# A change to a kernel

A Trainium2 kernel in raw Bass. Each change is traced through the code before it is run; then its result is given, and at the end why.

## The inputs

From the reference program:

~~~python
kernel_name = 'mk_xattn_ffn_d1_seqx_r4_555d32'
~~~

The reference program's inputs, by name, type and shape:

~~~text
x: float32 [4, 512, 512]
ctx_512: float32 [4, 512, 128]
L0_xattn_Wq: float32 [128, 128]
L0_xattn_Wk: float32 [128, 128]
L0_xattn_gamma_raw: float32 []
L0_ffn_gate_w: float32 [8, 512]
L0_ffn_w1: float32 [8, 352, 512]
L0_ffn_w2: float32 [8, 512, 352]
L0_ffn_w3: float32 [8, 352, 512]
L0_ffn_sw1: float32 [352, 512]
L0_ffn_sw2: float32 [512, 352]
L0_ffn_sw3: float32 [352, 512]
L0_ffn_expert_bias: float32 [8]
~~~

## The kernel

This version passes the check below. Parts that the changes do not touch are left out, as marked.

~~~python
from contextlib import ExitStack
import concourse.bass as bass
from concourse import mybir
ALU = mybir.AluOpType
ACT = mybir.ActivationFunctionType
AX = mybir.AxisListType
F32 = mybir.dt.float32
BF16 = mybir.dt.bfloat16
U32 = mybir.dt.uint32
I32 = mybir.dt.int32
P = 128
NB = 4
N = 512
D = 512
DC = 128
TOK = NB * N
TB = N // P
NT = NB * TB
DK = D // P
E = 8
HID = 352
HC = [(c, min(P, HID - c)) for c in range(0, HID, P)]
NH = len(HC)
TOPK_ATT = int(N * 0.3)
ROUNDS = (TOPK_ATT - 1) // 8
SIM_SCALE = 1.0 / (32.0 ** 0.5 * 4.0)
EPS = 1e-5
NEG = -3.0e38
GUESS = (0.35, 0.52, 0.70)
COUNTS = 3
AIM = float(TOPK_ATT - 4)
LEAST, MOST = float(TOPK_ATT - 8), float(TOPK_ATT - 1)
SLOTS = 2
REGION = TOK + P
U = 4
NR = -(-(TOK * SLOTS // P + E - 1) // U) * U
IDLE = NR - TOK * SLOTS // P
ROWS = E * REGION + IDLE * P
def xattn_moe_kernel(nc, x, ctxT, wqT, wkT, gamma, gate_wT, w1T, w3T, w2T, sw1T, sw3T, sw2T, bias, out):
    xs_dram = nc.dram_tensor("xs_sorted", (ROWS, D), BF16, kind="Internal").ap()
    ro_dram = nc.dram_tensor("routed_out", (NR * P, D), BF16, kind="Internal").ap()
    with ExitStack() as ctx:
        def sb(name, shape, dt=F32):
            return ctx.enter_context(nc.sbuf_tensor(name, shape, dt))
        def sem(name):
            return ctx.enter_context(nc.semaphore(name))
        bank = [ctx.enter_context(nc.psum_tensor(f"bank{i}", [P, 512], F32)) for i in range(8)]
# ... lines 48 to 53 left out
        ew1 = sb("ew1", [P, E, DK * HID], BF16)
        ew3 = sb("ew3", [P, E, DK * HID], BF16)
        ew2 = sb("ew2", [P, E, NH * D], BF16)
        xr = sb("xr", [P, NT, D])
# ... lines 58 to 60 left out
        S = sb("S", [P, 2, TB, N])
        A = sb("A", [P, TB, N])
        y = sb("y", [P, TB, D])
        yT = sb("yT", [P, 2, DK, N])
        work = sb("work", [P, 2, N])
        junk = sb("junk", [P, TB, N], BF16)
        junka = sb("junka", [P, N], BF16)
        sil = sb("sil", [P, 2, N])
        hsh = sb("hsh", [P, NH, N])
        xs = sb("xs", [P, 2, SLOTS, D], BF16)
        zrow = sb("zrow", [P, D], BF16)
        ident = sb("ident", [P, P])
        identb = sb("identb", [P, P], BF16)
        before = sb("before", [P, P], BF16)
# ... lines 75 to 77 left out
        ebase = sb("ebase", [P, E])
# ... lines 79 to 102 left out
        over = sb("over", [P, 2, TB], U32)
# ... lines 104 to 115 left out
        sc = sb("sc", [P, TB, E])
        scb = sb("scb", [P, TB, E])
        top = sb("top", [P, TB, 8])
        topi = sb("topi", [P, TB, 8], U32)
        topf = sb("topf", [P, TB, SLOTS])
        oh = sb("oh", [P, SLOTS, NT, E])
        shift = sb("shift", [P, E])
        outf = sb("outf", [P, SLOTS, NT])
        outu = sb("outu", [P, SLOTS, NT], U32)
        tmp8 = sb("tmp8", [P, SLOTS, TB, E])
        gate = sb("gate", [P, SLOTS, TB])
        Mb = sb("Mb", [P, TB, E], BF16)
        pos = sb("pos", [P, TB, E])
        posf = sb("posf", [P, SLOTS, NT])
        posu = sb("posu", [P, NT, SLOTS], U32)
        carry = sb("carry", [P, E])
        padf = sb("padf", [P, E])
# ... lines 133 to 135 left out
        ntl = sb("ntl", [P, E])
        cumm = sb("cumm", [P, E, E])
        cum = sb("cum", [P, E])
# ... lines 139 to 141 left out
        cprev = sb("cprev", [1, NR])
        ete = sb("ete", [1, NR])
        rowf = sb("rowf", [1, NR])
        etab = sb("etab", [1, NR], I32)
        rowtab = sb("rowtab", [1, NR], I32)
        def bf(v, shape_from, **kw):
            return v.bitcast(BF16).rearrange(shape_from, **kw)
        xin = bf(S[:, 0, 0:2, :].rearrange("p a n -> p (a n)"), "p (u d) -> p u d", u=U)
        osb = bf(S[:, 0, 2:4, :].rearrange("p a n -> p (a n)"), "p (u d) -> p u d", u=U)
        gb = bf(S[:, 1, 0:2, :].rearrange("p a n -> p (a n)"), "p (u k d) -> p u k d", u=2, k=SLOTS)
        xT = bf(S[:, 1, 2, :], "p (u c t) -> p u c t", u=2, c=DK)
        rsil = A[:, 0:2, 0:HID]
        rh = bf(A[:, 2, 0:NH * P], "p (u h) -> p u h", u=2)
# ... lines 155 to 162 left out
        consts = sem("consts")
# ... lines 164 to 193 left out
        sel_done = sem("sel_done")
        rank_mm = sem("rank_mm")
        pos_done = sem("pos_done")
        xs_done = sem("xs_done")
        scat = [sem(f"scat{i}") for i in range(2 * SLOTS)]
        zero_set = sem("zero_set")
        idle_zeroed = sem("idle_zeroed")
        pad_idx = sem("pad_idx")
        pad_out = sem("pad_out")
        tables = sem("tables")
        out_rows = sem("out_rows")
        g_mm = sem("g_mm")
        u_mm = sem("u_mm")
        sil_done = sem("sil_done")
        hsh_done = sem("hsh_done")
        so_mm = sem("so_mm")
        so_add = sem("so_add")
        xin_in = [sem(f"xin_in{i}") for i in range(U)]
        rx_mm = sem("rx_mm")
        rx_sb = sem("rx_sb")
        rg_mm = sem("rg_mm")
# ... lines 215 to 219 left out
        ro_mm = sem("ro_mm")
        ro_sb = sem("ro_sb")
        ro_out = [sem(f"ro_out{i}") for i in range(U)]
        got = [sem(f"got{i}") for i in range(2)]
        comb = sem("comb")
        stored = sem("stored")
        dve_step = sem("dve_step")
        block = ctx.enter_context(nc.Block())
        x_v = x.rearrange("(t p) d -> p t d", p=P)
        out_v = out.rearrange("(t p) d -> p t d", p=P)
        @block.sync
        def _(sp):
            sp.dma_start(wq[:, :], wqT).then_inc(qkw_in, 16)
            sp.dma_start(wk[:, :], wkT).then_inc(qkw_in, 16)
            sp.dma_start(hT[:, 0, :], ctxT[:, 0:N]).then_inc(ctx_in[0], 16)
            sp.dma_start(xr[:, 0:TB, :], x_v[:, 0:TB, :]).then_inc(x_in[0], 16)
            sp.dma_start(gam[:, 0:1], gamma.to_broadcast([P, 1])).then_inc(small_in, 16)
            sp.dma_start(biasb[:, :], bias.to_broadcast([P, E])).then_inc(small_in, 16)
            sp.dma_start(gw[:, :, :], gate_wT).then_inc(small_in, 16)
            sp.dma_start(hT[:, 1, :], ctxT[:, N:2 * N]).then_inc(ctx_in[1], 16)
            sp.dma_start(xr[:, TB:2 * TB, :], x_v[:, TB:2 * TB, :]).then_inc(x_in[1], 16)
            sp.dma_start(sw1[:, :, :], sw1T).then_inc(shared_in, 16)
            sp.dma_start(sw3[:, :, :], sw3T).then_inc(shared_in, 16)
            for c, (h0, hn) in enumerate(HC):
                sp.dma_start(sw2[0:hn, c, :], sw2T[h0:h0 + hn, :]).then_inc(shared_in, 16)
            for b in range(2, NB):
                sp.wait_ge(qk_mm, 2 * (b - 1))
                sp.dma_start(hT[:, b % 2, :], ctxT[:, b * N:(b + 1) * N]).then_inc(ctx_in[b], 16)
                sp.dma_start(xr[:, b * TB:(b + 1) * TB, :], x_v[:, b * TB:(b + 1) * TB, :]).then_inc(x_in[b], 16)
            sp.wait_ge(tables, 1)
            for s in scat:
                sp.wait_ge(s, 16 * NT // 2)
            sp.wait_ge(pad_out, 16 * E)
            sp.wait_ge(idle_zeroed, 16)
            def load(t, u):
                row = sp.value_load(rowtab[0:1, bass.ds(t, 1)], min_val=0, max_val=ROWS - P)
                sp.dma_start(xin[:, u, :], xs_dram[bass.ds(row, P), :]).then_inc(xin_in[u], 16)
            for u in range(U):
                load(u, u)
            with sp.Fori(1, NR // U) as it:
                for u in range(U):
                    sp.wait_ge(rx_mm, it * U + (u + 1 - U))
                    load(it * U + u, u)
            for g in range(NT):
                sp.wait_ge(comb, g + 1)
                sp.dma_start(out_v[:, g, :], xr[:, g, :]).then_inc(stored, 16)
            sp.wait_ge(stored, 16 * NT)
        @block.gpsimd
        def _(pool):
            g_ = nc.gpsimd
            g_.memset(ident[:, :], 0.0).then_inc(const_base, 1)
            g_.memset(before[:, :], 1.0).then_inc(const_base, 1)
            g_.memset(tri8[:, :, :], 1.0).then_inc(const_base, 1)
            g_.memset(zrow[:, :], 0.0).then_inc(zero_set, 1)
            g_.memset(onesb[:, :], 1.0).then_inc(consts, 1)
            g_.memset(mhalf[:, :], -0.5).then_inc(consts, 1)
            g_.memset(half[:, :], 0.5).then_inc(consts, 1)
            g_.memset(onef[:, :], 1.0).then_inc(consts, 1)
            g_.iota(iota8[:, :], [[1, E]], base=0, channel_multiplier=0,
                    allow_small_or_imprecise_dtypes=True).then_inc(consts, 1)
            g_.iota(iotap[:, :], [[0, 1]], base=0, channel_multiplier=1,
                    allow_small_or_imprecise_dtypes=True).then_inc(consts, 1)
            g_.iota(ebase[:, :], [[REGION, E]], base=0, channel_multiplier=0,
                    allow_small_or_imprecise_dtypes=True).then_inc(consts, 1)
            g_.iota(k128[:, :], [[P, TOK // P]], base=0, channel_multiplier=0,
                    allow_small_or_imprecise_dtypes=True).then_inc(consts, 1)
# ... lines 286 to 288 left out
            g_.affine_select(out=ident[:, :], in_=ident[:, :], compare_op=ALU.not_equal, fill=1.0,
                             base=0, pattern=[[-1, P]], channel_multiplier=1).then_inc(consts, 1)
            g_.affine_select(out=before[:, :], in_=before[:, :], compare_op=ALU.is_gt, fill=0.0,
                             base=0, pattern=[[1, P]], channel_multiplier=-1).then_inc(consts, 1)
            g_.affine_select(out=tri8[:, :, :], in_=tri8[:, :, :], compare_op=ALU.is_ge, fill=0.0,
                             base=0, pattern=[[1, E], [-1, E]], channel_multiplier=0).then_inc(consts, 1)
            pool.wait_ge(zero_set, 1)
            pool.dma_start(xs_dram[E * REGION:ROWS, :].rearrange("(t p) d -> p t d", p=P),
                           zrow[:, :].rearrange("p (t d) -> p t d", t=1).to_broadcast([P, IDLE, D])
                           ).then_inc(idle_zeroed, 16)
            def deviation(b):
                pool.wait_ge(var_s, b + 1)
                g_.tensor_tensor(sds[:, :], mvs[:, :, 1], half[:, :], ALU.pow).then_inc(std_s, 1)
            def inverse1(b):
                pool.wait_ge(var1, b + 1)
                g_.tensor_tensor(rs[:, :], ve[:, :], mhalf[:, :], ALU.pow).then_inc(rstd1, 1)
            def inverse2(b):
                pool.wait_ge(var2, b + 1)
                g_.tensor_tensor(rs2[:, :], ve2[:, :], mhalf[:, :], ALU.pow).then_inc(rstd2, 1)
# ... lines 308 to 314 left out
            for b in range(NB):
# ... lines 316 to 318 left out
                if b + 1 < NB:
                    deviation(b + 1)
                    inverse1(b + 1)
                pool.wait_ge(pos_done, b + 1)
                for i in range(TB):
                    g = b * TB + i
                    for k in range(SLOTS):
                        pool.wait_ge(xs_done, g * SLOTS + k + 1)
                        g_.indirect_dma_start(
                            xs_dram, bass.IndirectOffsetOnAxis(posu[:, g, k:k + 1], 0),
                            xs[:, g % 2, k, :], None).then_inc(scat[g % 2 * SLOTS + k], 16)
            pool.wait_ge(pad_idx, 1)
            for e in range(E):
                g_.indirect_dma_start(xs_dram, bass.IndirectOffsetOnAxis(padu[:, e:e + 1], 0),
                                      zrow[:, :], None).then_inc(pad_out, 16)
            pool.wait_ge(tables, 1)
            with pool.Fori(0, NR // U) as it:
                for u in range(U):
                    pool.wait_ge(ro_sb, it * U + (u + 1))
                    pool.dma_start(ro_dram[bass.ds((it * U + u) * P, P), :], osb[:, u, :]).then_inc(ro_out[u], 16)
            for s in ro_out:
                pool.wait_ge(s, 16 * (NR // U))
            pool.wait_ge(out_rows, 1)
            for g in range(NT):
                if g >= 2:
                    pool.wait_ge(comb, g - 1)
                for k in range(SLOTS):
                    g_.indirect_dma_start(gb[:, g % 2, k, :], None, ro_dram,
                                          bass.IndirectOffsetOnAxis(outu[:, k, g:g + 1], 0)).then_inc(got[g % 2], 16)
        @block.scalar
        def _(act):
            def qk_copy(b):
                for j, (dst, n) in enumerate(((qT, 0), (kT, 1))):
                    act.wait_ge(qk_mm, 2 * b + j + 1)
                    nc.scalar.copy(dst[:, :], bank[n][:, :]).then_inc(qk_sb, 1)
# ... lines 354 to 401 left out
            def scaled(b):
                act.wait_ge(gates, b + 1)
                for i in range(TB):
                    g = b * TB + i
                    for k in range(SLOTS):
                        if g >= 2:
                            act.wait_ge(scat[g % 2 * SLOTS + k], 16 * (g // 2))
                        nc.scalar.activation(xs[:, g % 2, k, :], y[:, i, :], ACT.Copy,
                                             scale=gate[:, k, i:i + 1]).then_inc(xs_done, 1)
            def silu_shared(b, c):
                n, hn = b * NH + c, HC[c][1]
                act.wait_ge(g_mm, n + 1)
                if n >= 2:
                    act.wait_ge(hsh_done, n - 1)
                nc.scalar.activation(sil[0:hn, n % 2, :], bank[4][0:hn, :], ACT.Silu).then_inc(sil_done, 1)
# ... lines 417 to 446 left out
            def silu_routed(t, u):
                act.wait_ge(rg_mm, t + 1)
                nc.scalar.activation(rsil[:, u % 2, :], bank[u % 2][:, 0:HID], ACT.Silu).then_inc(rs_done, 1)
            def out_routed(t, u):
                act.wait_ge(ro_mm, t + 1)
                nc.scalar.copy(osb[:, u % U, :], bank[6][:, :]).then_inc(ro_sb, 1)
            def step(it, u, first=False, second=False):
                t, v = it * U + u, (u - 1) % U
                if not first or u >= 2:
                    act.wait_ge(rh_done, t - 1)
                silu_routed(t, u)
                if first and u == 0:
                    return
                if u == 0 and not second:
                    act.wait_ge(ro_out[v], it * 16 - 16)
                elif u >= 1 and not first:
                    act.wait_ge(ro_out[v], it * 16)
                out_routed(t - 1, v)
# ... lines 465 to 474 left out
        def _(pe):
            def project(b):
                if b == 0:
                    pe.wait_ge(qkw_in, 32)
                pe.wait_ge(ctx_in[b], 16)
                for j, w in enumerate((wq, wk)):
                    if b >= 1:
                        pe.wait_ge(sim_sb, (b - 1) * TB + 3 + j)
                    nc.tensor.matmul(bank[j][:, :], w[:, :], hT[:, b % 2, :], start=True, stop=True).then_inc(qk_mm, 1)
            def similarity(b):
                pe.wait_ge(qk_sb, 2 * b + 2)
                for i in range(TB):
                    if i >= 2:
                        pe.wait_ge(sim_sb, b * TB + i - 1)
                    nc.tensor.matmul(bank[i % 2][:, :], qT[:, i * P:(i + 1) * P], kT[:, :],
                                     start=True, stop=True).then_inc(sim_mm, 1)
# ... lines 491 to 532 left out
            def shared_g(b, c):
                h0, hn = HC[c]
                n = b * NH + c
                if n == 0:
                    pe.wait_ge(shared_in, 16 * (2 + NH))
                if n >= 1:
                    pe.wait_ge(sil_done, n)
                if c == 0 and b >= 1:
                    pe.wait_ge(so_add, b * TB)
                for k in range(DK):
                    mm = nc.tensor.matmul(bank[4][0:hn, :], sw1[:, k, h0:h0 + hn], yT[:, b % 2, k, :],
                                          start=(k == 0), stop=(k == DK - 1))
                mm.then_inc(g_mm, 1)
            def shared_u(b, c):
                h0, hn = HC[c]
                n = b * NH + c
                if n >= 1:
                    pe.wait_ge(hsh_done, n)
                for k in range(DK):
                    mm = nc.tensor.matmul(bank[5][0:hn, :], sw3[:, k, h0:h0 + hn], yT[:, b % 2, k, :],
                                          start=(k == 0), stop=(k == DK - 1))
                mm.then_inc(u_mm, 1)
            def shared_out(b):
                pe.wait_ge(hsh_done, (b + 1) * NH)
                for i in range(TB):
                    if i >= 2:
                        pe.wait_ge(so_add, b * TB + i - 1)
                    for c, (h0, hn) in enumerate(HC):
                        mm = nc.tensor.matmul(bank[6 - 2 * (i % 2)][:, :], hsh[0:hn, c, i * P:(i + 1) * P],
                                              sw2[0:hn, c, :], start=(c == 0), stop=(c == NH - 1))
                    mm.then_inc(so_mm, 1)
            def flag_sum(b):
                pe.wait_ge(found_done, b + 1)
                nc.tensor.matmul(bank[7][0:1, 2 * TB * E + E:2 * TB * E + E + 1], found[:, :], onef[:, :],
                                 start=True, stop=True).then_inc(flag_mm, 1)
            project(0)
            pe.wait_ge(const_dve, 1)
            pe.wait_ge(consts, 12)
            similarity(0)
            project(1)
            similarity(1)
# ... lines 574 to 595 left out
                shared_g(NB - 1, c)
                shared_u(NB - 1, c)
            shared_out(NB - 1)
            def turn_x(t, u, turn):
                pe.wait_ge(xin_in[u], turn * 16 + 16)
                for c in range(DK):
                    mm = nc.tensor.transpose(bank[2 + u % 2][:, :].bitcast(BF16)[:, c * P:(c + 1) * P],
                                             xin[:, u, c * P:(c + 1) * P], identb[:, :])
                mm.then_inc(rx_mm, 1)
            def up(e, w, dst, u):
                for k in range(DK):
                    mm = nc.tensor.matmul(dst[:, 0:HID], xT[:, u % 2, k, :], w[:, e, k * HID:(k + 1) * HID],
                                          start=(k == 0), stop=(k == DK - 1))
                return mm
            def turn_h(u):
                for c in range(NH):
                    mm = nc.tensor.transpose(bank[7][:, :].bitcast(BF16)[:, c * P:(c + 1) * P],
                                             rh[:, u % 2, c * P:(c + 1) * P], identb[:, :])
                mm.then_inc(rt_mm, 1)
            def down(e):
                for c, (h0, hn) in enumerate(HC):
                    mm = nc.tensor.matmul(bank[6][:, :], rhT[0:hn, c, :], ew2[0:hn, e, c * D:(c + 1) * D],
                                          start=(c == 0), stop=(c == NH - 1))
                mm.then_inc(ro_mm, 1)
            def expert(t):
                return pe.value_load(etab[0:1, bass.ds(t, 1)], min_val=0, max_val=E - 1)
            def step(it, u, e1, e, first=False, last=False):
                t = it * U + u
                if not last:
                    if not first or u >= 1:
                        pe.wait_ge(rx_sb, t)
                    turn_x(t + 1, (u + 1) % U, it + (u + 1) // U)
                pe.wait_ge(rx_sb, t + 1)
                if not first or u >= 2:
                    pe.wait_ge(rs_done, t - 1)
                up(e, ew1, bank[u % 2], u).then_inc(rg_mm, 1)
                e2 = expert(t + 1) if u + 1 < U else None
                if not first or u >= 1:
                    pe.wait_ge(rh_done, t)
                    if not first or u >= 2:
                        pe.wait_ge(rt_sb, t - 1)
                    turn_h(u - 1)
                up(e, ew3, bank[4 + u % 2], u).then_inc(ru_mm, 1)
                if not first or u >= 1:
                    pe.wait_ge(rt_sb, t)
                    if not first or u >= 2:
                        pe.wait_ge(ro_sb, t - 1)
                    down(e1)
                return e2
            def turn(it, first=False, last=False):
                e1, e = None if first else expert(it * U - 1), expert(it * U)
                for u in range(U):
                    e1, e = e, step(it, u, e1, e, first=first, last=last and u == U - 1)
                return e1
            pe.wait_ge(tables, 1)
            pe.wait_ge(experts_in, 16 * E * (2 + NH))
            pe.wait_ge(const_dve, 2)
            pe.wait_ge(so_add, NT)
            turn_x(0, 0, 0)
            turn(0, first=True)
            with pe.Fori(1, NR // U - 1) as it:
                turn(it)
            e1 = turn(NR // U - 1, last=True)
            t = NR
            pe.wait_ge(rh_done, t)
            pe.wait_ge(rt_sb, t - 1)
            turn_h(U - 1)
            pe.wait_ge(rt_sb, t)
            pe.wait_ge(ro_sb, t - 1)
            down(e1)
        @block.vector
        def _(dve):
            steps = [0]
            def mark(ins):
                steps[0] += 1
                return ins.then_inc(dve_step, 1)
            def settle():
                dve.wait_ge(dve_step, steps[0])
# ... lines 674 to 818 left out
            def coefficients2(b):
                dve.wait_ge(rstd2, b + 1)
                v_.scalar_tensor_tensor(nm2[:, :], rs2[:, :], -1.0, mv2[:, :, 0], ALU.mult, ALU.mult).then_inc(coef2, 1)
            def route(b):
# ... lines 823 to 833 left out
                settle()
                io = iota8[:, :].rearrange("p (t e) -> p t e", t=1).to_broadcast([P, TB, E])
                for k in range(SLOTS):
                    mark(v_.tensor_tensor(oh[:, k, b * TB:(b + 1) * TB, :], io, topf[:, :, k:k + 1].to_broadcast([P, TB, E]), ALU.is_equal))
                settle()
                if b >= 1:
                    dve.wait_ge(xs_done, b * TB * SLOTS)
                v_.tensor_tensor(Mb[:, :, :], oh[:, 0, b * TB:(b + 1) * TB, :], oh[:, 1, b * TB:(b + 1) * TB, :], ALU.add).then_inc(sel_done, 1)
                for k in range(SLOTS):
                    mark(v_.tensor_tensor(tmp8[:, k, :, :], oh[:, k, b * TB:(b + 1) * TB, :], sc[:, :, :], ALU.mult))
                settle()
                v_.tensor_reduce(gate[:, :, :].rearrange("p k t -> p (k t)"),
                                 tmp8[:, :, :, :].rearrange("p k t e -> p (k t) e"), AX.X, ALU.add).then_inc(gates, 1)
            def place(b):
                dve.wait_ge(rank_mm, b + 1)
# ... lines 849 to 851 left out
                mark(v_.tensor_tensor(pos[:, :, :], bank[7][:, o:2 * o].rearrange("p (t e) -> p t e", e=E), cb, ALU.add))
                settle()
                for k in range(SLOTS):
                    mark(v_.tensor_tensor(tmp8[:, k, :, :], oh[:, k, b * TB:(b + 1) * TB, :], pos[:, :, :], ALU.mult))
                mark(v_.tensor_tensor(carry[:, :], carry[:, :], bank[7][:, 2 * o:2 * o + E], ALU.add))
                settle()
                mark(v_.tensor_reduce(posf[:, :, b * TB:(b + 1) * TB], tmp8[:, :, :, :], AX.X, ALU.add))
                settle()
                v_.tensor_copy(posu[:, b * TB:(b + 1) * TB, :].rearrange("p t k -> p k t"), posf[:, :, b * TB:(b + 1) * TB]).then_inc(pos_done, 1)
            def mult_shared(b, c):
                n, hn = b * NH + c, HC[c][1]
                dve.wait_ge(sil_done, n + 1)
                dve.wait_ge(u_mm, n + 1)
                if b >= 1:
                    dve.wait_ge(so_mm, b * TB)
                v_.tensor_tensor(hsh[0:hn, c, :], sil[0:hn, n % 2, :], bank[5][0:hn, :], ALU.mult).then_inc(hsh_done, 1)
            def add_shared(b, tiles=range(TB)):
                for i in tiles:
                    g = b * TB + i
                    dve.wait_ge(so_mm, g + 1)
                    v_.tensor_tensor(xr[:, g, :], xr[:, g, :], bank[6 - 2 * (i % 2)][:, :], ALU.add).then_inc(so_add, 1)
            def make_tables():
# ... lines 874 to 877 left out
                KT = TOK // P
# ... lines 879 to 897 left out
                settle()
                mark(v_.tensor_tensor(cprev[:, :], tnum[:, :], cprev[:, :], ALU.subtract))
                mark(v_.tensor_scalar(et[:, :], et[:, :], float(REGION), None, ALU.mult))
                mark(v_.tensor_copy(etab[:, :], ete[:, :]))
                settle()
                mark(v_.scalar_tensor_tensor(rowf[:, :], cprev[:, :], float(P), et[:, :], ALU.mult, ALU.add))
                settle()
                v_.tensor_copy(rowtab[:, :], rowf[:, :]).then_inc(tables, 1)
            def output_rows():
                mark(v_.tensor_tensor(shift[:, :], cum[:, :], ntl[:, :], ALU.subtract))
                settle()
                mark(v_.scalar_tensor_tensor(shift[:, :], shift[:, :], float(P), ebase[:, :], ALU.mult, ALU.subtract))
                settle()
                mark(v_.tensor_tensor(oh[:, :, :, :].rearrange("p k t e -> p (k t) e"),
                                      oh[:, :, :, :].rearrange("p k t e -> p (k t) e"),
                                      shift[:, :].rearrange("p (t e) -> p t e", t=1).to_broadcast([P, SLOTS * NT, E]), ALU.mult))
                settle()
                mark(v_.tensor_reduce(outf[:, :, :], oh[:, :, :, :], AX.X, ALU.add))
                settle()
                mark(v_.tensor_tensor(outf[:, :, :], outf[:, :, :], posf[:, :, :], ALU.add))
                settle()
                v_.tensor_copy(outu[:, :, :], outf[:, :, :]).then_inc(out_rows, 1)
            dve.wait_ge(gamma_sig, 1)
            mark(v_.tensor_scalar(gam[:, 2:3], gam[:, 1:2], -1.0, 1.0, ALU.mult, ALU.add))
            mark(v_.tensor_scalar(gam[:, 3:4], gam[:, 1:2], 0.5, None, ALU.mult))
            dve.wait_ge(consts, 12)
            mark(v_.tensor_copy(carry[:, :], ebase[:, :]))
            v_.tensor_copy(identb[:, :], ident[:, :]).then_inc(const_dve, 1)
            settle()
            search_start(0)
# ... lines 928 to 954 left out
            mult_shared(NB - 2, 2)
            add_shared(NB - 2)
            make_tables()
            output_rows()
            for c in range(NH):
                mult_shared(NB - 1, c)
            add_shared(NB - 1)
            def out_x(t, u):
                dve.wait_ge(rx_mm, t + 1)
                v_.tensor_copy(xT[:, u % 2, :, :].rearrange("p c t -> p (c t)"),
                               bank[2 + u % 2][:, :].bitcast(BF16)[:, 0:DK * P]).then_inc(rx_sb, 1)
            def out_h(t):
                dve.wait_ge(rt_mm, t + 1)
                v_.tensor_copy(rhT[:, :, :].rearrange("p c t -> p (c t)"),
                               bank[7][:, :].bitcast(BF16)[:, 0:NH * P]).then_inc(rt_sb, 1)
            def mult(t, u):
                dve.wait_ge(rs_done, t + 1)
                dve.wait_ge(ru_mm, t + 1)
                v_.tensor_tensor(rh[:, u % 2, 0:HID], rsil[:, u % 2, :], bank[4 + u % 2][:, 0:HID], ALU.mult).then_inc(rh_done, 1)
            def step(it, u, first=False, last=False):
                t = it * U + u
                if not last:
                    if not first or u >= 1:
                        dve.wait_ge(ru_mm, t)
                    out_x(t + 1, u + 1)
                if not first or u >= 1:
                    if not first or u >= 2:
                        dve.wait_ge(ro_mm, t - 1)
                    out_h(t - 1)
                if not first or u >= 2:
                    dve.wait_ge(rt_mm, t - 1)
                mult(t, u)
            dve.wait_ge(so_add, NT)
            v_.memset(A[:, 2, 0:NH * P], 0.0).then_inc(const_dve, 1)
            dve.wait_ge(const_dve, 2)
            out_x(0, 0)
            for u in range(U):
                step(0, u, first=True)
            with dve.Fori(1, NR // U - 1) as it:
                for u in range(U):
                    step(it, u)
            for u in range(U):
                step(NR // U - 1, u, last=(u == U - 1))
            dve.wait_ge(ro_mm, NR - 1)
            out_h(NR - 1)
            for g in range(NT):
                dve.wait_ge(got[g % 2], 32 * (g // 2 + 1))
                mark(v_.tensor_tensor(xr[:, g, :], xr[:, g, :], gb[:, g % 2, 0, :], ALU.add))
                settle()
                v_.tensor_tensor(xr[:, g, :], xr[:, g, :], gb[:, g % 2, 1, :], ALU.add).then_inc(comb, 1)
def kernel(x, ctx_512, L0_xattn_Wq, L0_xattn_Wk, L0_xattn_gamma_raw, L0_ffn_gate_w, L0_ffn_w1, L0_ffn_w2, L0_ffn_w3,
           L0_ffn_sw1, L0_ffn_sw2, L0_ffn_sw3, L0_ffn_expert_bias):
    import numpy as np
    import concourse.bacc as bacc
    from concourse.bass_utils import run_bass_kernel_spmd
    def up(w):
        return np.ascontiguousarray(np.asarray(w).T.reshape(DK, P, -1).transpose(1, 0, 2))
# ... lines 1012 to 1027 left out
    args = [nc.dram_tensor(name, a.shape, mybir.dt.from_np(a.dtype), kind="ExternalInput").ap()
            for name, a in arrays.items()]
    out = nc.dram_tensor("out", (TOK, D), F32, kind="ExternalOutput").ap()
# ... lines 1031 to 1034 left out
~~~

## The check

Each version is built for the chip and then run in the instruction-level simulator with its race detector on. The run must end, and the outputs must be finite and agree with the reference within bounds. A version can fail by a data race, a semaphore race, a deadlock, NaN or inf, wrong values, a read of memory that it has not written, or a refusal by the build. The simulator fills memory that was never written with NaN and refuses most reads of bytes that still belong to an earlier tile.

## Change 1, to the kernel above

~~~diff
--- before.py
+++ after.py
@@ -33,12 +33,15 @@
 SLOTS = 2
 REGION = TOK + P
 U = 4
-NR = -(-(TOK * SLOTS // P + E - 1) // U) * U
+V = 8
+ID = 2
+NR = -(-(TOK * SLOTS // P + E - 1) // V) * V
 IDLE = NR - TOK * SLOTS // P
 ROWS = E * REGION + IDLE * P
+NPAD = E + IDLE
 def xattn_moe_kernel(nc, x, ctxT, wqT, wkT, gamma, gate_wT, w1T, w3T, w2T, sw1T, sw3T, sw2T, bias, out):
-    xs_dram = nc.dram_tensor("xs_sorted", (ROWS, D), BF16, kind="Internal").ap()
-    ro_dram = nc.dram_tensor("routed_out", (NR * P, D), BF16, kind="Internal").ap()
+    xs_dram = nc.dram_tensor("xs_sorted", (ROWS, D + ID), BF16, kind="Internal").ap()
+    ro_dram = nc.dram_tensor("routed_out", (TOK * SLOTS + NPAD * P, D), BF16, kind="Internal").ap()
     with ExitStack() as ctx:
         def sb(name, shape, dt=F32):
             return ctx.enter_context(nc.sbuf_tensor(name, shape, dt))
@@ -67,8 +70,10 @@
         junka = sb("junka", [P, N], BF16)
         sil = sb("sil", [P, 2, N])
         hsh = sb("hsh", [P, NH, N])
-        xs = sb("xs", [P, 2, SLOTS, D], BF16)
-        zrow = sb("zrow", [P, D], BF16)
+        xs = sb("xs", [P, 2, SLOTS, D + ID], BF16)
+        zrow = sb("zrow", [P, D + ID * NPAD], BF16)
+        ids = sb("ids", [P, NT, SLOTS], U32)
+        rid = sb("rid", [P, V], U32)
         ident = sb("ident", [P, P])
         identb = sb("identb", [P, P], BF16)
         before = sb("before", [P, P], BF16)
@@ -118,15 +123,12 @@
         top = sb("top", [P, TB, 8])
         topi = sb("topi", [P, TB, 8], U32)
         topf = sb("topf", [P, TB, SLOTS])
-        oh = sb("oh", [P, SLOTS, NT, E])
-        shift = sb("shift", [P, E])
-        outf = sb("outf", [P, SLOTS, NT])
-        outu = sb("outu", [P, SLOTS, NT], U32)
+        oh = sb("oh", [P, SLOTS, TB, E])
         tmp8 = sb("tmp8", [P, SLOTS, TB, E])
         gate = sb("gate", [P, SLOTS, TB])
         Mb = sb("Mb", [P, TB, E], BF16)
         pos = sb("pos", [P, TB, E])
-        posf = sb("posf", [P, SLOTS, NT])
+        posf = sb("posf", [P, SLOTS, TB])
         posu = sb("posu", [P, NT, SLOTS], U32)
         carry = sb("carry", [P, E])
         padf = sb("padf", [P, E])
@@ -142,13 +144,17 @@
         cprev = sb("cprev", [1, NR])
         ete = sb("ete", [1, NR])
         rowf = sb("rowf", [1, NR])
-        etab = sb("etab", [1, NR], I32)
+        place8 = sb("place8", [1, V])
+        word = sb("word", [1, NR // V])
+        words = sb("words", [1, NR // V], I32)
         rowtab = sb("rowtab", [1, NR], I32)
         def bf(v, shape_from, **kw):
             return v.bitcast(BF16).rearrange(shape_from, **kw)
-        xin = bf(S[:, 0, 0:2, :].rearrange("p a n -> p (a n)"), "p (u d) -> p u d", u=U)
-        osb = bf(S[:, 0, 2:4, :].rearrange("p a n -> p (a n)"), "p (u d) -> p u d", u=U)
-        gb = bf(S[:, 1, 0:2, :].rearrange("p a n -> p (a n)"), "p (u k d) -> p u k d", u=2, k=SLOTS)
+        xin = S[:, 0, :, :].bitcast(BF16)[:, :, 0:D + ID]
+        osb = bf(S[:, 1, 0:2, :].rearrange("p a n -> p (a n)"), "p (u d) -> p u d", u=U)
+        back = [bf(yT[:, :, :, :].rearrange("p a c n -> p (a c n)"), "p (t k d) -> p t k d", t=NT // 2, k=SLOTS),
+                ew1[:, :, :].rearrange("p e n -> p (e n)")[:, 0:NT // 2 * SLOTS * D].rearrange(
+                    "p (t k d) -> p t k d", t=NT // 2, k=SLOTS)]
         xT = bf(S[:, 1, 2, :], "p (u c t) -> p u c t", u=2, c=DK)
         rsil = A[:, 0:2, 0:HID]
         rh = bf(A[:, 2, 0:NH * P], "p (u h) -> p u h", u=2)
@@ -197,11 +203,11 @@
         xs_done = sem("xs_done")
         scat = [sem(f"scat{i}") for i in range(2 * SLOTS)]
         zero_set = sem("zero_set")
+        id_set = sem("id_set")
         idle_zeroed = sem("idle_zeroed")
         pad_idx = sem("pad_idx")
         pad_out = sem("pad_out")
         tables = sem("tables")
-        out_rows = sem("out_rows")
         g_mm = sem("g_mm")
         u_mm = sem("u_mm")
         sil_done = sem("sil_done")
@@ -220,7 +226,8 @@
         ro_mm = sem("ro_mm")
         ro_sb = sem("ro_sb")
         ro_out = [sem(f"ro_out{i}") for i in range(U)]
-        got = [sem(f"got{i}") for i in range(2)]
+        back_in = [sem(f"back_in{i}") for i in range(NT // 2)]
+        sum_mm = sem("sum_mm")
         comb = sem("comb")
         stored = sem("stored")
         dve_step = sem("dve_step")
@@ -242,6 +249,10 @@
             sp.dma_start(sw3[:, :, :], sw3T).then_inc(shared_in, 16)
             for c, (h0, hn) in enumerate(HC):
                 sp.dma_start(sw2[0:hn, c, :], sw2T[h0:h0 + hn, :]).then_inc(shared_in, 16)
+            sp.wait_ge(zero_set, 3)
+            for j in range(IDLE):
+                r0, z0 = E * REGION + j * P, ID * (E + j)
+                sp.dma_start(xs_dram[r0:r0 + P, :], zrow[:, z0:z0 + D + ID]).then_inc(idle_zeroed, 16)
             for b in range(2, NB):
                 sp.wait_ge(qk_mm, 2 * (b - 1))
                 sp.dma_start(hT[:, b % 2, :], ctxT[:, b * N:(b + 1) * N]).then_inc(ctx_in[b], 16)
@@ -250,7 +261,7 @@
             for s in scat:
                 sp.wait_ge(s, 16 * NT // 2)
             sp.wait_ge(pad_out, 16 * E)
-            sp.wait_ge(idle_zeroed, 16)
+            sp.wait_ge(idle_zeroed, 16 * IDLE)
             def load(t, u):
                 row = sp.value_load(rowtab[0:1, bass.ds(t, 1)], min_val=0, max_val=ROWS - P)
                 sp.dma_start(xin[:, u, :], xs_dram[bass.ds(row, P), :]).then_inc(xin_in[u], 16)
@@ -258,22 +269,37 @@
                 load(u, u)
             with sp.Fori(1, NR // U) as it:
                 for u in range(U):
-                    sp.wait_ge(rx_mm, it * U + (u + 1 - U))
+                    sp.wait_ge(rx_sb, it * U + (u + 1 - U))
                     load(it * U + u, u)
-            for g in range(NT):
-                sp.wait_ge(comb, g + 1)
-                sp.dma_start(out_v[:, g, :], xr[:, g, :]).then_inc(stored, 16)
-            sp.wait_ge(stored, 16 * NT)
+            for s in ro_out:
+                sp.wait_ge(s, 16 * (NR // U))
+            ro_v = ro_dram[0:TOK * SLOTS, :].rearrange("(t p k) d -> p t k d", p=P, k=SLOTS)
+            for h in range(NT // 2):
+                g = 2 * h
+                if g == 0:
+                    sp.wait_ge(so_mm, NT)
+                if g == NT // 2:
+                    sp.wait_ge(rg_mm, NR)
+                sp.dma_start(back[g // (NT // 2)][:, g % (NT // 2):g % (NT // 2) + 2, :, :],
+                             ro_v[:, g:g + 2, :, :]).then_inc(back_in[h], 16)
+            for h in range(NT // 2):
+                sp.wait_ge(comb, 2 * h + 2)
+                sp.dma_start(out_v[:, 2 * h:2 * h + 2, :], xr[:, 2 * h:2 * h + 2, :]).then_inc(stored, 16)
+            sp.wait_ge(stored, 16 * NT // 2)
         @block.gpsimd
         def _(pool):
             g_ = nc.gpsimd
             g_.memset(ident[:, :], 0.0).then_inc(const_base, 1)
             g_.memset(before[:, :], 1.0).then_inc(const_base, 1)
             g_.memset(tri8[:, :, :], 1.0).then_inc(const_base, 1)
-            g_.memset(zrow[:, :], 0.0).then_inc(zero_set, 1)
+            g_.memset(zrow[:, 0:D], 0.0).then_inc(zero_set, 1)
+            g_.iota(zrow[:, D:D + ID * NPAD].bitcast(U32), [[P, NPAD]], base=TOK * SLOTS, channel_multiplier=1).then_inc(zero_set, 1)
+            g_.iota(ids[:, :, :], [[SLOTS * P, NT], [1, SLOTS]], base=0, channel_multiplier=SLOTS).then_inc(zero_set, 1)
             g_.memset(onesb[:, :], 1.0).then_inc(consts, 1)
             g_.memset(mhalf[:, :], -0.5).then_inc(consts, 1)
             g_.memset(half[:, :], 0.5).then_inc(consts, 1)
+            for u in range(V):
+                g_.memset(place8[:, u:u + 1], float(E ** u)).then_inc(consts, 1)
             g_.memset(onef[:, :], 1.0).then_inc(consts, 1)
             g_.iota(iota8[:, :], [[1, E]], base=0, channel_multiplier=0,
                     allow_small_or_imprecise_dtypes=True).then_inc(consts, 1)
@@ -292,10 +318,6 @@
                              base=0, pattern=[[1, P]], channel_multiplier=-1).then_inc(consts, 1)
             g_.affine_select(out=tri8[:, :, :], in_=tri8[:, :, :], compare_op=ALU.is_ge, fill=0.0,
                              base=0, pattern=[[1, E], [-1, E]], channel_multiplier=0).then_inc(consts, 1)
-            pool.wait_ge(zero_set, 1)
-            pool.dma_start(xs_dram[E * REGION:ROWS, :].rearrange("(t p) d -> p t d", p=P),
-                           zrow[:, :].rearrange("p (t d) -> p t d", t=1).to_broadcast([P, IDLE, D])
-                           ).then_inc(idle_zeroed, 16)
             def deviation(b):
                 pool.wait_ge(var_s, b + 1)
                 g_.tensor_tensor(sds[:, :], mvs[:, :, 1], half[:, :], ALU.pow).then_inc(std_s, 1)
@@ -324,27 +346,20 @@
                     g = b * TB + i
                     for k in range(SLOTS):
                         pool.wait_ge(xs_done, g * SLOTS + k + 1)
+                        g_.tensor_copy(xs[:, g % 2, k, D:D + ID].bitcast(U32), ids[:, g, k:k + 1]).then_inc(id_set, 1)
+                        pool.wait_ge(id_set, g * SLOTS + k + 1)
                         g_.indirect_dma_start(
                             xs_dram, bass.IndirectOffsetOnAxis(posu[:, g, k:k + 1], 0),
                             xs[:, g % 2, k, :], None).then_inc(scat[g % 2 * SLOTS + k], 16)
+            pool.wait_ge(zero_set, 3)
             pool.wait_ge(pad_idx, 1)
             for e in range(E):
                 g_.indirect_dma_start(xs_dram, bass.IndirectOffsetOnAxis(padu[:, e:e + 1], 0),
-                                      zrow[:, :], None).then_inc(pad_out, 16)
-            pool.wait_ge(tables, 1)
-            with pool.Fori(0, NR // U) as it:
-                for u in range(U):
-                    pool.wait_ge(ro_sb, it * U + (u + 1))
-                    pool.dma_start(ro_dram[bass.ds((it * U + u) * P, P), :], osb[:, u, :]).then_inc(ro_out[u], 16)
-            for s in ro_out:
-                pool.wait_ge(s, 16 * (NR // U))
-            pool.wait_ge(out_rows, 1)
-            for g in range(NT):
-                if g >= 2:
-                    pool.wait_ge(comb, g - 1)
-                for k in range(SLOTS):
-                    g_.indirect_dma_start(gb[:, g % 2, k, :], None, ro_dram,
-                                          bass.IndirectOffsetOnAxis(outu[:, k, g:g + 1], 0)).then_inc(got[g % 2], 16)
+                                      zrow[:, ID * e:ID * e + D + ID], None).then_inc(pad_out, 16)
+            for t in range(NR):
+                pool.wait_ge(ro_sb, t + 1)
+                g_.indirect_dma_start(ro_dram, bass.IndirectOffsetOnAxis(rid[:, t % V:t % V + 1], 0),
+                                      osb[:, t % U, :], None).then_inc(ro_out[t % U], 16)
         @block.scalar
         def _(act):
             def qk_copy(b):
@@ -406,7 +421,7 @@
                     for k in range(SLOTS):
                         if g >= 2:
                             act.wait_ge(scat[g % 2 * SLOTS + k], 16 * (g // 2))
-                        nc.scalar.activation(xs[:, g % 2, k, :], y[:, i, :], ACT.Copy,
+                        nc.scalar.activation(xs[:, g % 2, k, 0:D], y[:, i, :], ACT.Copy,
                                              scale=gate[:, k, i:i + 1]).then_inc(xs_done, 1)
             def silu_shared(b, c):
                 n, hn = b * NH + c, HC[c][1]
@@ -567,7 +582,7 @@
                                  start=True, stop=True).then_inc(flag_mm, 1)
             project(0)
             pe.wait_ge(const_dve, 1)
-            pe.wait_ge(consts, 12)
+            pe.wait_ge(consts, 12 + V)
             similarity(0)
             project(1)
             similarity(1)
@@ -596,11 +611,11 @@
                 shared_g(NB - 1, c)
                 shared_u(NB - 1, c)
             shared_out(NB - 1)
-            def turn_x(t, u, turn):
-                pe.wait_ge(xin_in[u], turn * 16 + 16)
+            def turn_x(it, u):
+                pe.wait_ge(xin_in[u % U], it * (16 * V // U) + 16 * (u // U + 1))
                 for c in range(DK):
                     mm = nc.tensor.transpose(bank[2 + u % 2][:, :].bitcast(BF16)[:, c * P:(c + 1) * P],
-                                             xin[:, u, c * P:(c + 1) * P], identb[:, :])
+                                             xin[:, u % U, c * P:(c + 1) * P], identb[:, :])
                 mm.then_inc(rx_mm, 1)
             def up(e, w, dst, u):
                 for k in range(DK):
@@ -617,19 +632,20 @@
                     mm = nc.tensor.matmul(bank[6][:, :], rhT[0:hn, c, :], ew2[0:hn, e, c * D:(c + 1) * D],
                                           start=(c == 0), stop=(c == NH - 1))
                 mm.then_inc(ro_mm, 1)
-            def expert(t):
-                return pe.value_load(etab[0:1, bass.ds(t, 1)], min_val=0, max_val=E - 1)
+            words_of = [pe.alloc_register(f"experts{j}") for j in range(NR // V)]
+            def experts():
+                w = pe.snap(words_of[0], min_val=0, max_val=E ** V - 1)
+                return [(w >> 3 * u) & (E - 1) for u in range(V)]
             def step(it, u, e1, e, first=False, last=False):
-                t = it * U + u
+                t = it * V + u
                 if not last:
                     if not first or u >= 1:
                         pe.wait_ge(rx_sb, t)
-                    turn_x(t + 1, (u + 1) % U, it + (u + 1) // U)
+                    turn_x(it, u + 1)
                 pe.wait_ge(rx_sb, t + 1)
                 if not first or u >= 2:
                     pe.wait_ge(rs_done, t - 1)
                 up(e, ew1, bank[u % 2], u).then_inc(rg_mm, 1)
-                e2 = expert(t + 1) if u + 1 < U else None
                 if not first or u >= 1:
                     pe.wait_ge(rh_done, t)
                     if not first or u >= 2:
@@ -641,28 +657,42 @@
                     if not first or u >= 2:
                         pe.wait_ge(ro_sb, t - 1)
                     down(e1)
-                return e2
+            before_last = pe.alloc_register("last_expert")
             def turn(it, first=False, last=False):
-                e1, e = None if first else expert(it * U - 1), expert(it * U)
-                for u in range(U):
-                    e1, e = e, step(it, u, e1, e, first=first, last=last and u == U - 1)
-                return e1
-            pe.wait_ge(tables, 1)
+                e1 = None if first else pe.snap(before_last, min_val=0, max_val=E - 1)
+                for u, e in enumerate(experts()):
+                    step(it, u, e1, e, first=first, last=last and u == V - 1)
+                    e1 = e
+                pe.reg_alu(before_last, words_of[0], 3 * (V - 1), ALU.logical_shift_right)
+                for j in range(NR // V - 1):
+                    pe.reg_mov(words_of[j], words_of[j + 1])
             pe.wait_ge(experts_in, 16 * E * (2 + NH))
             pe.wait_ge(const_dve, 2)
             pe.wait_ge(so_add, NT)
-            turn_x(0, 0, 0)
+            pe.wait_ge(tables, 1)
+            for j, w in enumerate(words_of):
+                pe.reg_load(w, words[0:1, j:j + 1])
+            turn_x(0, 0)
             turn(0, first=True)
-            with pe.Fori(1, NR // U - 1) as it:
+            with pe.Fori(1, NR // V - 1) as it:
                 turn(it)
-            e1 = turn(NR // U - 1, last=True)
+            turn(NR // V - 1, last=True)
             t = NR
             pe.wait_ge(rh_done, t)
             pe.wait_ge(rt_sb, t - 1)
-            turn_h(U - 1)
+            turn_h(V - 1)
             pe.wait_ge(rt_sb, t)
             pe.wait_ge(ro_sb, t - 1)
-            down(e1)
+            down(pe.snap(before_last, min_val=0, max_val=E - 1))
+            pe.wait_ge(ro_sb, NR)
+            for g in range(NT):
+                pe.wait_ge(back_in[g // 2], 16)
+                if g >= 4:
+                    pe.wait_ge(comb, g - 3)
+                for k in range(SLOTS):
+                    mm = nc.tensor.matmul(bank[g % 4][:, :], identb[:, :], back[g // (NT // 2)][:, g % (NT // 2), k, :],
+                                          start=(k == 0), stop=(k == SLOTS - 1))
+                mm.then_inc(sum_mm, 1)
         @block.vector
         def _(dve):
             steps = [0]
@@ -834,13 +864,13 @@
                 settle()
                 io = iota8[:, :].rearrange("p (t e) -> p t e", t=1).to_broadcast([P, TB, E])
                 for k in range(SLOTS):
-                    mark(v_.tensor_tensor(oh[:, k, b * TB:(b + 1) * TB, :], io, topf[:, :, k:k + 1].to_broadcast([P, TB, E]), ALU.is_equal))
+                    mark(v_.tensor_tensor(oh[:, k, :, :], io, topf[:, :, k:k + 1].to_broadcast([P, TB, E]), ALU.is_equal))
                 settle()
                 if b >= 1:
                     dve.wait_ge(xs_done, b * TB * SLOTS)
-                v_.tensor_tensor(Mb[:, :, :], oh[:, 0, b * TB:(b + 1) * TB, :], oh[:, 1, b * TB:(b + 1) * TB, :], ALU.add).then_inc(sel_done, 1)
+                v_.tensor_tensor(Mb[:, :, :], oh[:, 0, :, :], oh[:, 1, :, :], ALU.add).then_inc(sel_done, 1)
                 for k in range(SLOTS):
-                    mark(v_.tensor_tensor(tmp8[:, k, :, :], oh[:, k, b * TB:(b + 1) * TB, :], sc[:, :, :], ALU.mult))
+                    mark(v_.tensor_tensor(tmp8[:, k, :, :], oh[:, k, :, :], sc[:, :, :], ALU.mult))
                 settle()
                 v_.tensor_reduce(gate[:, :, :].rearrange("p k t -> p (k t)"),
                                  tmp8[:, :, :, :].rearrange("p k t e -> p (k t) e"), AX.X, ALU.add).then_inc(gates, 1)
@@ -852,12 +882,12 @@
                 mark(v_.tensor_tensor(pos[:, :, :], bank[7][:, o:2 * o].rearrange("p (t e) -> p t e", e=E), cb, ALU.add))
                 settle()
                 for k in range(SLOTS):
-                    mark(v_.tensor_tensor(tmp8[:, k, :, :], oh[:, k, b * TB:(b + 1) * TB, :], pos[:, :, :], ALU.mult))
+                    mark(v_.tensor_tensor(tmp8[:, k, :, :], oh[:, k, :, :], pos[:, :, :], ALU.mult))
                 mark(v_.tensor_tensor(carry[:, :], carry[:, :], bank[7][:, 2 * o:2 * o + E], ALU.add))
                 settle()
-                mark(v_.tensor_reduce(posf[:, :, b * TB:(b + 1) * TB], tmp8[:, :, :, :], AX.X, ALU.add))
-                settle()
-                v_.tensor_copy(posu[:, b * TB:(b + 1) * TB, :].rearrange("p t k -> p k t"), posf[:, :, b * TB:(b + 1) * TB]).then_inc(pos_done, 1)
+                mark(v_.tensor_reduce(posf[:, :, :], tmp8[:, :, :, :], AX.X, ALU.add))
+                settle()
+                v_.tensor_copy(posu[:, b * TB:(b + 1) * TB, :].rearrange("p t k -> p k t"), posf[:, :, :]).then_inc(pos_done, 1)
             def mult_shared(b, c):
                 n, hn = b * NH + c, HC[c][1]
                 dve.wait_ge(sil_done, n + 1)
@@ -898,29 +928,19 @@
                 settle()
                 mark(v_.tensor_tensor(cprev[:, :], tnum[:, :], cprev[:, :], ALU.subtract))
                 mark(v_.tensor_scalar(et[:, :], et[:, :], float(REGION), None, ALU.mult))
-                mark(v_.tensor_copy(etab[:, :], ete[:, :]))
+                mark(v_.tensor_tensor(ete[:, :].rearrange("p (j u) -> p j u", u=V), ete[:, :].rearrange("p (j u) -> p j u", u=V),
+                                      place8[:, :].rearrange("p (j u) -> p j u", j=1).to_broadcast([1, NR // V, V]), ALU.mult))
                 settle()
                 mark(v_.scalar_tensor_tensor(rowf[:, :], cprev[:, :], float(P), et[:, :], ALU.mult, ALU.add))
+                mark(v_.tensor_reduce(word[:, :], ete[:, :].rearrange("p (j u) -> p j u", u=V), AX.X, ALU.add))
+                settle()
+                mark(v_.tensor_copy(words[:, :], word[:, :]))
                 settle()
                 v_.tensor_copy(rowtab[:, :], rowf[:, :]).then_inc(tables, 1)
-            def output_rows():
-                mark(v_.tensor_tensor(shift[:, :], cum[:, :], ntl[:, :], ALU.subtract))
-                settle()
-                mark(v_.scalar_tensor_tensor(shift[:, :], shift[:, :], float(P), ebase[:, :], ALU.mult, ALU.subtract))
-                settle()
-                mark(v_.tensor_tensor(oh[:, :, :, :].rearrange("p k t e -> p (k t) e"),
-                                      oh[:, :, :, :].rearrange("p k t e -> p (k t) e"),
-                                      shift[:, :].rearrange("p (t e) -> p t e", t=1).to_broadcast([P, SLOTS * NT, E]), ALU.mult))
-                settle()
-                mark(v_.tensor_reduce(outf[:, :, :], oh[:, :, :, :], AX.X, ALU.add))
-                settle()
-                mark(v_.tensor_tensor(outf[:, :, :], outf[:, :, :], posf[:, :, :], ALU.add))
-                settle()
-                v_.tensor_copy(outu[:, :, :], outf[:, :, :]).then_inc(out_rows, 1)
             dve.wait_ge(gamma_sig, 1)
             mark(v_.tensor_scalar(gam[:, 2:3], gam[:, 1:2], -1.0, 1.0, ALU.mult, ALU.add))
             mark(v_.tensor_scalar(gam[:, 3:4], gam[:, 1:2], 0.5, None, ALU.mult))
-            dve.wait_ge(consts, 12)
+            dve.wait_ge(consts, 12 + V)
             mark(v_.tensor_copy(carry[:, :], ebase[:, :]))
             v_.tensor_copy(identb[:, :], ident[:, :]).then_inc(const_dve, 1)
             settle()
@@ -955,12 +975,12 @@
             mult_shared(NB - 2, 2)
             add_shared(NB - 2)
             make_tables()
-            output_rows()
             for c in range(NH):
                 mult_shared(NB - 1, c)
             add_shared(NB - 1)
-            def out_x(t, u):
+            def out_x(t, u, it=0):
                 dve.wait_ge(rx_mm, t + 1)
+                v_.tensor_copy(rid[:, u % V:u % V + 1], xin[:, u % U, D:D + ID].bitcast(U32))
                 v_.tensor_copy(xT[:, u % 2, :, :].rearrange("p c t -> p (c t)"),
                                bank[2 + u % 2][:, :].bitcast(BF16)[:, 0:DK * P]).then_inc(rx_sb, 1)
             def out_h(t):
@@ -972,10 +992,14 @@
                 dve.wait_ge(ru_mm, t + 1)
                 v_.tensor_tensor(rh[:, u % 2, 0:HID], rsil[:, u % 2, :], bank[4 + u % 2][:, 0:HID], ALU.mult).then_inc(rh_done, 1)
             def step(it, u, first=False, last=False):
-                t = it * U + u
+                t = it * V + u
                 if not last:
                     if not first or u >= 1:
                         dve.wait_ge(ru_mm, t)
+                    if not first:
+                        dve.wait_ge(ro_out[(u + 1) % U], it * (16 * V // U) + 16 * ((u + 1) // U - 1))
+                    elif u + 1 == V:
+                        dve.wait_ge(ro_out[0], 16)
                     out_x(t + 1, u + 1)
                 if not first or u >= 1:
                     if not first or u >= 2:
@@ -988,20 +1012,18 @@
             v_.memset(A[:, 2, 0:NH * P], 0.0).then_inc(const_dve, 1)
             dve.wait_ge(const_dve, 2)
             out_x(0, 0)
-            for u in range(U):
+            for u in range(V):
                 step(0, u, first=True)
-            with dve.Fori(1, NR // U - 1) as it:
-                for u in range(U):
+            with dve.Fori(1, NR // V - 1) as it:
+                for u in range(V):
                     step(it, u)
-            for u in range(U):
-                step(NR // U - 1, u, last=(u == U - 1))
+            for u in range(V):
+                step(NR // V - 1, u, last=(u == V - 1))
             dve.wait_ge(ro_mm, NR - 1)
             out_h(NR - 1)
             for g in range(NT):
-                dve.wait_ge(got[g % 2], 32 * (g // 2 + 1))
-                mark(v_.tensor_tensor(xr[:, g, :], xr[:, g, :], gb[:, g % 2, 0, :], ALU.add))
-                settle()
-                v_.tensor_tensor(xr[:, g, :], xr[:, g, :], gb[:, g % 2, 1, :], ALU.add).then_inc(comb, 1)
+                dve.wait_ge(sum_mm, g + 1)
+                v_.tensor_tensor(xr[:, g, :], xr[:, g, :], bank[g % 4][:, :], ALU.add).then_inc(comb, 1)
 def kernel(x, ctx_512, L0_xattn_Wq, L0_xattn_Wk, L0_xattn_gamma_raw, L0_ffn_gate_w, L0_ffn_w1, L0_ffn_w2, L0_ffn_w3,
            L0_ffn_sw1, L0_ffn_sw2, L0_ffn_sw3, L0_ffn_expert_bias):
     import numpy as np
~~~

### Trace

1. The hunks in order.
- Constants: `V = 8`, `ID = 2`, NR = 40 (32 + 7 rounded up to 8), IDLE = 8, NPAD = 16, ROWS = 18432.
- `xs_dram` rows widen to 514 bf16; `ro_dram` has 4096 + 2048 rows.
- `xs` and `zrow` widen; new `ids`, `rid` [P, 8].
- `oh` and `posf` shrink to one batch; `etab` gives way to `place8` [1, 8], `word`, `words` [1, 5].
- `xin` and `osb` move inside `S`; `back` aliases `yT` and `ew1`.
- Semaphores: `id_set`, `back_in`, `sum_mm` added; `out_rows`, `got` removed.
- SP: idle rows, reload on `rx_sb`, linear read-back, paired stores.
- Pool: two iotas, `place8` memsets, id copy, scatter by `rid`.
- ACT: `scaled` writes `0:D`.
- PE: `consts` 20, experts from registers, final sum in banks 0 to 3.
- DVE: packed word, `rid` copy, `ro_out` waits, final add.

2. Layouts. `S[:, 0]` as bf16 is [P, 4, 1024], so 514 columns fit per slot. `osb` is 2048 bf16 = 4 × 512, in `S[:, 1, 0:2]`, apart from `xT` in `S[:, 1, 2]`. `yT` is 8192 bf16 = 8 × 2 × 512, and `ew1` has 11264 ≥ 8192. The U32 views start at byte 1024 of `zrow` and at multiples of 1028 plus 1024 in `xs`, all divisible by 4. The window `zrow[:, 2e:2e + 514]` ends in u32 entry e, value 4096 + 128e + p, at most 6143 < 6144. `ids` = 256g + 2p + k matches `(t p k)`. Shapes and indices agree.

3. Counts. `consts` gains 8 memsets, so 12 + V = 20. `zero_set` reaches 3 from the memset and two iotas; SP waits for 3 before the idle DMAs, Pool before the padding scatter. `idle_zeroed` is 8 × 16 = 128. `turn_x(it, u + 1)` for tile 8 (it = 0, u = 8) waits 48 on `xin_in[0]`, the third load of slot 0; tile 13 (it = 1, u = 5) waits 32 + 32 = 64, the fourth load of slot 1. The largest word is 8^8 − 1 = 2^24 − 1, exact in fp32. `words` is settled before `tables` increments.

4. DVE waits on `ro_out`. `rid` slot (t+1) % 8 was last used by the scatter of tile t − 7. For it = 0, u = 7 the wait `ro_out[0] >= 16` is tile 0's scatter. For it = 1, u = 0 the wait is 32 − 16 = 16 on `ro_out[1]`, tile 1's scatter, before tile 9 takes slot 1. For it = 1, u = 7 it is 32 + 16 = 48 on `ro_out[0]`, tile 8's, before tile 16. For it = 4, u = 6 it is 128 on `ro_out[3]`, tile 31's. All lie eight tiles back, so no cycle forms. Can different increments meet them? The next DMA on the same semaphore needs `ro_sb`, and ACT's `wait_ge(ro_out[v], it * 16)` precedes that copy, so one DMA per semaphore is in flight.

5. The id copy on Pool. `tensor_copy(xs[:, g % 2, k, D:D + ID]...)` overwrites bytes the scatter of g − 2 read. Pool waits `xs_done >= g * SLOTS + k + 1`, whose activation followed `wait_ge(scat[...], 16 * (g // 2))`; that closes the overwrite. `wait_ge(id_set, ...)` orders the copy before its scatter.

6. The read of `ids`. The first copy (g = 0) reads `ids`, written by the iota that increments `zero_set`. Pool's `wait_ge(zero_set, 1)` was removed and `wait_ge(zero_set, 3)` stands after the loop. Does a chain remain? SP waits `zero_set >= 3`, then loads batches 2 and 3; `deviation(b + 1)` ties Pool to DVE progress, which reaches those loads only for later batches. For b = 0 the printed chain is `consts >= 20` on DVE, then `pos_done`; the `consts` increments come from Pool instructions issued after the iota. The Trainium skill, GPSIMD Engine Reference, names the hazard as a read of partitions a different core wrote; here each core reads its own 16 partitions. Lines 286 to 288, 308 to 314 and 316 to 318 are left out.

7. The `rid` copy in `out_x`: `v_.tensor_copy(rid[:, u % V:u % V + 1], xin[:, u % U, D:D + ID].bitcast(U32))`. Its input is ordered: PE waited on `xin_in`, then `rx_mm`, which DVE waits on. The instruction has no `.then_inc` and no `mark`. Two other agents touch its bytes:
- SP reloads `xin[:, u, :]` after `rx_sb >= it * U + u + 1 − U`. For tile 4 that is `rx_sb >= 1`, raised by the next instruction, the `xT` copy of tile 0.
- Pool reads `rid[:, 0]` after `ro_sb >= 1`, a chain through `rx_sb`, `rg_mm`, `rh_done`, `rt_sb`, `ro_mm`.
Does the `xT` copy's increment cover the earlier copy? The Trainium skill, VectorE: DVE Perf Modes, says the next op's start is held by the pipeline flush, but that this is no data-visibility fence, and that a semaphore or one intervening op removes a stale read. For Pool's read many DVE instructions and semaphore waits lie between (`rh_done`, `rt_sb`, and DVE's own later instructions), and the queue is in order. For SP's overwrite the read of one 4-byte element per partition precedes a 512-element copy on a strict FIFO queue, whose completion raises `rx_sb`. The printed code also relies on explicit `settle()` for same-engine read-after-write, which is absent here. Both accesses are ordered through the later instruction's completion, not through their own.

8. Does the U32 copy keep the value? Ids stay below 6144, exact through fp32.

9. Read-back. SP waits every `ro_out` to 160, all 40 scatters. `back[0]` over `yT`: `so_mm >= 16` follows `hsh_done`, hence `g_mm` and `u_mm`; the other `yT` readers (logits) are left out but precede routing and `tables`. `back[1]` over `ew1` waits `rg_mm >= 40`, the last reader. Each of the 4096 rows is written once provided each routed row lies in some tile. Could a tile be processed twice? A padding window may appear in one tile only per expert; the idle mapping in `make_tables` is left out, and with up to 8 spare tiles and IDLE = 8 the rows suffice.

10. Final sum. PE waits `ro_sb >= 40`, after every silu on banks 0 and 1 (ACT order through `rh_done`); banks 2 and 3 were last read under `rx_sb >= 40`. Bank g % 4 is reused after `comb >= g − 3`. The bf16 identity matmul has N = 512 with `start` on k = 0. `xr` stores wait `comb >= 2h + 2`; `stored` ends at `16 * NT // 2` = 128 from 8 DMAs.

11. PE registers. `experts()` snaps `words_of[0]`; `before_last` is snapped at the turn's start and rewritten after its eight steps, before the shift of the words. The loop `Fori(1, 4)` runs three turns; five turns use five words. The tail `down` snaps the fresh value. The Trainium skill does not say how many registers PE has; eight lazily evaluated expert values times three weight tensors is a build risk that the printed lines cannot size.

12. Weighing. No certain fault appears. Ranked risks: the `rid` copy with no increment of its own against SP's reload of `xin` and Pool's scatter, closed by `.then_inc(rx_sb, 1)` on the following copy and `sp.wait_ge(rx_sb, ...)`; the `ids` read without a printed `zero_set` wait; register pressure. A detector that credits only an instruction's own increment would report a race at tile 4's load. The forecast is a pass, with a data race as the nearest alternative.

Verdict before the run: it passes the check (chance of passing: 52 in 100).

### Result

The version passed the check.

## Why change 1 passed

A near version failed with a data race:

~~~text
RaceCondition: Single-core race (core 0)
WRITE(routed_out) without proper synchronization with prior op WRITE(routed_out) that updates ro_out0 to 64, but this WRITE only waited on ro_out0 >= 48. Both are SDMA packets (numbered per (queue, engine) ring, over the whole run, in the order their producers registered them): prior is packet #93 on SWDGE queue 0 (qPoolDynamic) engine 15; current is packet #95 on SWDGE queue 0 (qPoolDynamic) engine 8: different SDMA engines of one queue, and nothing but a waited semaphore orders packets across engines. Remedy: wait the earlier DMA's semaphore before issuing the later one, or keep every packet [cut]
[cut]
~~~

From that version to this one (the hunks that bear on the fault; one other is left out):

~~~diff
--- before.py
+++ after.py
@@ -39,7 +39,8 @@
 IDLE = NR - TOK * SLOTS // P
 ROWS = E * REGION + IDLE * P
+NPAD = E + IDLE
 def xattn_moe_kernel(nc, x, ctxT, wqT, wkT, gamma, gate_wT, w1T, w3T, w2T, sw1T, sw3T, sw2T, bias, out):
     xs_dram = nc.dram_tensor("xs_sorted", (ROWS, D + ID), BF16, kind="Internal").ap()
-    ro_dram = nc.dram_tensor("routed_out", (TOK * SLOTS + P, D), BF16, kind="Internal").ap()
+    ro_dram = nc.dram_tensor("routed_out", (TOK * SLOTS + NPAD * P, D), BF16, kind="Internal").ap()
     with ExitStack() as ctx:
         def sb(name, shape, dt=F32):
@@ -71,5 +72,5 @@
         hsh = sb("hsh", [P, NH, N])
         xs = sb("xs", [P, 2, SLOTS, D + ID], BF16)
-        zrow = sb("zrow", [P, D + ID], BF16)
+        zrow = sb("zrow", [P, D + ID * NPAD], BF16)
         ids = sb("ids", [P, NT, SLOTS], U32)
         rid = sb("rid", [P, V], U32)
@@ -249,4 +250,8 @@
             for c, (h0, hn) in enumerate(HC):
                 sp.dma_start(sw2[0:hn, c, :], sw2T[h0:h0 + hn, :]).then_inc(shared_in, 16)
+            sp.wait_ge(zero_set, 3)
+            for j in range(IDLE):
+                r0, z0 = E * REGION + j * P, ID * (E + j)
+                sp.dma_start(xs_dram[r0:r0 + P, :], zrow[:, z0:z0 + D + ID]).then_inc(idle_zeroed, 16)
             for b in range(2, NB):
                 sp.wait_ge(qk_mm, 2 * (b - 1))
@@ -289,5 +294,5 @@
             g_.memset(tri8[:, :, :], 1.0).then_inc(const_base, 1)
             g_.memset(zrow[:, 0:D], 0.0).then_inc(zero_set, 1)
-            g_.iota(zrow[:, D:D + ID].bitcast(U32), [[0, 1]], base=TOK * SLOTS, channel_multiplier=1).then_inc(zero_set, 1)
+            g_.iota(zrow[:, D:D + ID * NPAD].bitcast(U32), [[P, NPAD]], base=TOK * SLOTS, channel_multiplier=1).then_inc(zero_set, 1)
             g_.iota(ids[:, :, :], [[SLOTS * P, NT], [1, SLOTS]], base=0, channel_multiplier=SLOTS).then_inc(zero_set, 1)
             g_.memset(onesb[:, :], 1.0).then_inc(consts, 1)
@@ -314,8 +319,4 @@
             g_.affine_select(out=tri8[:, :, :], in_=tri8[:, :, :], compare_op=ALU.is_ge, fill=0.0,
                              base=0, pattern=[[1, E], [-1, E]], channel_multiplier=0).then_inc(consts, 1)
-            pool.wait_ge(zero_set, 3)
-            pool.dma_start(xs_dram[E * REGION:ROWS, :].rearrange("(t p) d -> p t d", p=P),
-                           zrow[:, :].rearrange("p (t d) -> p t d", t=1).to_broadcast([P, IDLE, D + ID])
-                           ).then_inc(idle_zeroed, 16)
             def deviation(b):
                 pool.wait_ge(var_s, b + 1)
@@ -351,13 +352,13 @@
                             xs_dram, bass.IndirectOffsetOnAxis(posu[:, g, k:k + 1], 0),
                             xs[:, g % 2, k, :], None).then_inc(scat[g % 2 * SLOTS + k], 16)
+            pool.wait_ge(zero_set, 3)
             pool.wait_ge(pad_idx, 1)
             for e in range(E):
                 g_.indirect_dma_start(xs_dram, bass.IndirectOffsetOnAxis(padu[:, e:e + 1], 0),
-                                      zrow[:, :], None).then_inc(pad_out, 16)
-            with pool.Fori(0, NR // V) as it:
-                for u in range(V):
-                    pool.wait_ge(ro_sb, it * V + (u + 1))
-                    g_.indirect_dma_start(ro_dram, bass.IndirectOffsetOnAxis(rid[:, u:u + 1], 0),
-                                          osb[:, u % U, :], None).then_inc(ro_out[u % U], 16)
+                                      zrow[:, ID * e:ID * e + D + ID], None).then_inc(pad_out, 16)
+            for t in range(NR):
+                pool.wait_ge(ro_sb, t + 1)
+                g_.indirect_dma_start(ro_dram, bass.IndirectOffsetOnAxis(rid[:, t % V:t % V + 1], 0),
+                                      osb[:, t % U, :], None).then_inc(ro_out[t % U], 16)
         @block.scalar
         def _(act):
~~~

The weakest place is the scatter into `ro_dram` through `rid`. Each scatter follows `ro_sb` and the earlier scatter of its own `osb` slot, so neighbouring tiles are in flight together. The message gives the rule: only a waited semaphore orders packets across DMA engines. The Trainium skill, DMA: Bandwidth & Descriptors, agrees. In-flight scatters must therefore name different rows.

In the near version the iota `[[0, 1]], base=TOK * SLOTS` gave every padding and idle row the id 4096 + p, inside one spare block (`TOK * SLOTS + P` rows). Two tiles whose padding or idle rows carried the same id wrote the same row. `ro_out0` reaching 64 is slot 0's fourth scatter, tile 12. The later write knew only 48, so it is likely tile 13, 14 or 15.

Here `[[P, NPAD]]` writes 16 ids per partition, 4096 + 128j + p, up to 6143. `zrow[:, ID * e:ID * e + D + ID]` gives expert e's padding id j = e, `z0 = ID * (E + j)` does the same for idle blocks, and `ro_dram` has `NPAD * P` = 2048 spare rows in place of 128. No two scatters then share a spare row, provided each block appears in one tile, which left-out lines decide. The chip was not run.

The trace in hindsight. Step 2 held the deciding fact, the ids 4096 + 128e + p below 6144, but treated it as a bounds check. Step 9 asked whether a row is written twice and closed it partly on the left-out lines of `make_tables`. Step 12 never ranked write-after-write between unordered scatters, the fault the near version met. The check settles three doubts: the `rid` copy without its own increment (step 7), the `ids` read without a printed `zero_set` wait (step 6) and PE register pressure (step 11, a guess) all stand in the passing version and raised nothing. On the chip they are not run.

To carry over. When a linear store becomes an indirect scatter with several DMAs in flight, check that padding and idle rows carry destination ids distinct across those DMAs, even if the rows are never read, because, as the message puts it, nothing but a waited semaphore orders packets across engines.
